# A change to a kernel

A Trainium2 kernel in Tile. Each change is traced through the code before it is run; then its result is given, and at the end why.

## The inputs

The reference program's inputs, by name, type and shape:

~~~text
L0_attn_a_x: float32 [1, 1024, 512]
L0_attn_a_wq: float32 [512, 512]
L0_attn_a_wk: float32 [512, 512]
L0_attn_a_wv: float32 [512, 512]
L0_attn_a_wo: float32 [512, 512]
L0_attn_b_Wq: float32 [4096, 512]
L0_attn_b_Wk: float32 [1024, 512]
L0_attn_b_Wv: float32 [1024, 512]
L0_attn_b_Wo: float32 [512, 4096]
L0_attn_b_q_norm_w: float32 [128]
L0_attn_b_k_norm_w: float32 [128]
L0_ffn_W_base: float32 [512, 512]
L0_ffn_b_base: float32 [512]
L0_ffn_W_router: float32 [8, 512]
L0_ffn_lora_A: float32 [8, 16, 512]
L0_ffn_lora_B: float32 [8, 512, 16]
~~~

## The kernel

This version passes the check below. Parts that the changes do not touch are left out, as marked.

~~~python
import math
from contextlib import ExitStack
import concourse.bass as bass
import concourse.tile as tile
from concourse import mybir
from concourse.masks import make_identity
from concourse._compat import with_exitstack
F32 = mybir.dt.float32
BF16 = mybir.dt.bfloat16
AF = mybir.ActivationFunctionType
ALU = mybir.AluOpType
AX = mybir.AxisListType
PSUM = bass.MemoryType.PSUM
P = 128
T = 1024
NT = T // P
C = 512
KC = C // P
QC = 512
NQC = T // QC
LN_EPS = 1e-5
NEG = -(2.0**100)
HA = 32
DA = C // HA
PADA = 32
NCA = HA * PADA // P
HB = 32
HKV = 8
GRP = HB // HKV
DB = 128
B = 32
RMS_EPS = 1e-6
E = 8
R = 16
ER = E * R
LORA_SCALE = 32.0 / 16.0
def alibi_slopes(n_heads):
    start = 2 ** (-(2 ** (-(math.log2(n_heads) - 3))))
    return [start * start**i for i in range(n_heads)]
def interleave(*gens):
    live = list(gens)
    while live:
        for g in list(live):
            try:
                next(g)
            except StopIteration:
                live.remove(g)
class Block:
    def __init__(self, ctx, tc, x_in):
        self.tc, self.nc = tc, tc.nc
        nc = self.nc
        cp = self.cp = ctx.enter_context(tc.tile_pool(name="const", bufs=1))
        self.sm = ctx.enter_context(tc.tile_pool(name="small", bufs=4))
        self.rank = cp.tile([P, NT // 2, E], F32, tag="rank", name="rank")
        self.x = [cp.tile([P, C], F32, tag=f"x{i}", name=f"x{i}") for i in range(NT)]
# ... lines 56 to 58 left out
        self.ident = cp.tile([P, P], F32, tag="ident", name="ident")
        make_identity(nc, self.ident)
        self.mhalf = cp.tile([P, NT * GRP], F32, tag="mhalf", name="mhalf")
# ... lines 62 to 65 left out
    def rsqrt(self, out, in_, shape):
        n = math.prod(shape)
        e = self.mhalf[:, :n]
        if len(shape) == 2:
            e = e.rearrange("p (a b) -> p a b", b=shape[1])
        self.nc.gpsimd.tensor_tensor(out, in_, e, ALU.pow)
    def transpose4(self, tp, srcs, name, tag="tp"):
        ps = tp.tile([P, 4, P], F32, tag=tag, name=f"tp_{name}")
        for j, s in enumerate(srcs):
            self.nc.tensor.transpose(ps[:, j, :], s, self.ident)
        return ps
    def normalized(self, i, xn, name, in_order=False, scalar=False):
        nc, sm = self.nc, self.sm
        st = sm.tile([P, 6], F32, tag="ln_st", name=f"st_{name}{i}")
# ... lines 80 to 82 left out
        mv = sm.tile([P, 2], F32, tag="ln_mv", name=f"mv_{name}{i}")
        nc.vector.bn_aggr(mv, st)
        ve = sm.tile([P, 1], F32, tag="ln_ve", name=f"ve_{name}{i}")
        nc.vector.tensor_scalar_add(ve, mv[:, 1:2], LN_EPS)
        rs = sm.tile([P, 1], F32, tag="ln_rs", name=f"rs_{name}{i}")
        self.rsqrt(rs, ve, [1])
        if scalar:
            mb = sm.tile([P, 1], F32, tag="ln_mb", name=f"mb_{name}{i}")
# ... lines 91 to 95 left out
    def channels(self, xn, dst, tp, name, tag="tp"):
        ps = self.transpose4(tp, [xn[:, k * P : (k + 1) * P] for k in range(KC)], name, tag)
        self.nc.scalar.copy(dst, ps)
    def attention_a(self, ctx_pool, wqT, wkT, wvT, rot, midway, tail):
        nc, tc = self.nc, self.tc
        xnT = ctx_pool.tile([P, NT, KC, P], F32, tag="o", name="xnTa")
        xnTs = [xnT[:, i] for i in range(NT)]
        with ExitStack() as ctx:
            ap = ctx.enter_context(tc.tile_pool(name="a_qkv", bufs=1))
            qT = ap.tile([P, NCA, T], F32, tag="qT", name="qT")
            kT = ap.tile([P, NCA, T], F32, tag="kT", name="kT")
            v_p = ap.tile([P, NT, HA + 1, DA + 1], F32, tag="v_p", name="v_p")
            nc.gpsimd.memset(v_p[:, :, :HA, DA : DA + 1], 1.0)
            nc.gpsimd.memset(v_p[:, :, HA, :], 0.0)
            ps_s = ctx.enter_context(tc.tile_pool(name="a_s", bufs=7, space=PSUM))
            ps_o = ctx.enter_context(tc.tile_pool(name="a_o", bufs=1, space=PSUM))
            pt = ctx.enter_context(tc.tile_pool(name="a_pt", bufs=5))
            work = ctx.enter_context(tc.tile_pool(name="a_x", bufs=4))
            project_qk, project_v = self.project_a(ap, pt, work, ps_s, xnTs, qT, kT, v_p, wqT, wkT, wvT, rot)
            return self.attend_a(ctx_pool, pt, work, ps_s, ps_o, qT, kT, v_p, project_qk, project_v, midway, tail)
    def project_a(self, ap, pt, work, ps_s, xnTs, qT, kT, v_p, wqT, wkT, wvT, rot):
        nc = self.nc
        w = {}
        def load(n, src, queue):
            w[n] = pt.tile([P, KC, C], F32, tag="p", name=f"w{n}")
            queue.dma_start(w[n], src.rearrange("(k p) n -> p k n", p=P))
        load("q", wqT, nc.scalar)
        rt = ap.tile([P, 4, NT], F32, tag="rot", name="rot_sb")
# ... lines 124 to 131 left out
        for n, fill in (("q", 0.0), ("k", 1.0)):
            t = pt.tile([P, 2, HA, PADA], F32, tag="p", name=f"r{n}")
            nc.gpsimd.memset(t[:, :, :, DA : DA + 1], fill)
            nc.gpsimd.memset(t[:, :, :, DA + 1 : PADA], 0.0)
            rows[n] = [t[:, a] for a in range(2)]
        def project(i, n):
            ps = ps_s.tile([P, C], F32, tag="s", name=f"pj_{n}{i}")
            for kc in range(KC):
                nc.tensor.matmul(ps, lhsT=xnTs[i][:, kc, :], rhs=w[n][:, kc, :], start=(kc == 0), stop=(kc == KC - 1))
            return ps
        def rotate(i, n, r, ps):
            cos, sin = rt[:, r, i : i + 1], rt[:, r + 1, i : i + 1]
            xs = work.tile([P, C], F32, tag="w", name=f"xs_{n}{i}")
            nc.scalar.activation(xs, ps, AF.Copy, scale=sin)
            pv = ps.rearrange("p (h d two) -> p h d two", d=DA // 2, two=2)
            sv = xs.rearrange("p (h d two) -> p h d two", d=DA // 2, two=2)
            dv = rows[n][i % 2][:, :, :DA].rearrange("p h (d two) -> p h d two", two=2)
            nc.vector.scalar_tensor_tensor(dv[:, :, :, 0], pv[:, :, :, 0], cos, sv[:, :, :, 1], ALU.mult, ALU.subtract)
            nc.vector.scalar_tensor_tensor(dv[:, :, :, 1], pv[:, :, :, 1], cos, sv[:, :, :, 0], ALU.mult, ALU.add)
        def to_rows(i, n, dst):
            for c0 in range(0, NCA, 4):
                src = [rows[n][i % 2][:, (c0 + c) * 4 : (c0 + c + 1) * 4, :].rearrange("p h d -> p (h d)") for c in range(4)]
                ps = self.transpose4(ps_s, src, f"a{n}{i}_{c0}", tag="s")
                copy = nc.scalar.copy if c0 else nc.vector.tensor_copy
                copy(dst[:, c0 : c0 + 4, i * P : (i + 1) * P], ps)
        pending = []
        def project_qk():
            def layernorm(i):
                return self.normalized(i, work.tile([P, C], F32, tag="xn", name=f"xn_a{i}", bufs=3), "a", in_order=True)
            def columns(i, xn):
                self.channels(xn, xnTs[i], ps_s, f"a{i}", tag="s")
            columns(0, layernorm(0))
            xn = layernorm(1)
            for i in range(NT):
                ps = project(i, "q")
                nxt = layernorm(i + 2) if i + 2 < NT else None
                rotate(i, "q", 2, ps)
                if i + 1 < NT:
                    columns(i + 1, xn)
                xn = nxt
                rotate(i, "k", 0, project(i, "k"))
                while pending:
                    to_rows(*pending.pop(0))
                pending.extend([(i, "q", qT), (i, "k", kT)])
                yield
        def project_v():
            for i in range(NT):
                ps = project(i, "v")
                while pending:
                    to_rows(*pending.pop(0))
                nc.scalar.copy(v_p[:, i, :HA, :DA], ps.rearrange("p (h d) -> p h d", d=DA))
                yield
        return project_qk(), project_v()
    def attend_a(self, ctx_pool, pt, work, ps_s, ps_o, qT, kT, v_p, project_qk, project_v, midway, tail):
        nc, tc = self.nc, self.tc
        HC = P // PADA
        with ExitStack() as ctx:
            cp = ctx.enter_context(tc.tile_pool(name="a_c", bufs=1))
            qk = ctx.enter_context(tc.tile_pool(name="a_qk", bufs=2))
            o_sb = []
            next(project_qk)
            mask = cp.tile([P, QC], BF16, tag="mask", name="mask")
            nc.gpsimd.memset(mask, 0.0)
            nc.gpsimd.affine_select(
                out=mask, in_=mask, compare_op=ALU.is_ge, fill=NEG, base=QC - P, pattern=[[-1, QC]], channel_multiplier=1
            )
            identb = cp.tile([P, P], BF16, tag="identb", name="identb")
            make_identity(nc, identb)
            maskT = cp.tile([P, P], BF16, tag="maskT", name="maskT")
            nc.gpsimd.memset(maskT, 0.0)
            nc.gpsimd.affine_select(
                out=maskT, in_=maskT, compare_op=ALU.is_ge, fill=NEG, base=0, pattern=[[1, P]], channel_multiplier=-1
            )
            by_rows = [[(3, 0)], [(2, 0), (0, 0)], [(1, 0)], [(4, 0)], [(5, 0)], [(6, 0)], [(7, 0)]]
            by_rows += [[(7, 1)], [(6, 1), (4, 1)], [(5, 1)]]
            by_cols = [[(0, 0)], [(0, 1), (0, 3)], [(0, 2)], [(1, 0)], [(1, 1)], [(1, 2)], [(1, 3)]]
            by_cols += [[(1, 4)], [(1, 5), (1, 7)], [(1, 6)]]
            NP = len(by_rows)
            negs, parts, outs = {}, {}, {}
            def neg(c, half):
                if (c, half) not in negs:
                    negs[c, half] = qk.tile([P, HC, NT // 2], F32, tag="neg", name=f"neg{c}_{half}", bufs=3)
                return negs[c, half]
            def v_cols(b, h):
                return v_p[:, b].rearrange("p h d -> p (h d)")[:, h * (DA + 1) : h * (DA + 1) + PADA]
            def rows_of(j):
                return slice(j * PADA, (j + 1) * PADA)
            def placed(pieces, width):
                at = 0
                for x in pieces:
                    yield *x, at, at + width(*x)
                    at += width(*x)
            def row_pieces(n):
                return list(placed(by_rows[n], lambda i, kc: min(QC, (i + 1) * P - kc * QC)))
            def col_pieces(n):
                return list(placed(by_cols[n], lambda qc, b: min(QC, (qc + 1) * QC - b * P)))
            def on_diagonal(qc, b):
                return b * P >= qc * QC
            def row_scores(c, n, heads, made):
                for j in heads:
                    made[j] = ps_s.tile([P, QC], F32, tag="s", name=f"s{c}_{n}_{j}")
                for i, kc, at, end in row_pieces(n):
                    for j in heads:
                        nc.tensor.matmul(
                            made[j][:, at:end],
                            lhsT=qT[rows_of(j), c, i * P : (i + 1) * P],
                            rhs=kT[rows_of(j), c, kc * QC : kc * QC + end - at],
                            start=True,
                            stop=True,
                        )
                        yield
            def maxima(c, n, heads, made):
                for j in heads:
                    for i, kc, at, end in row_pieces(n):
                        s, w = made[j][:, at:end], end - at
                        if i >= NT // 2 and kc == 0:
                            if (c, i) not in parts:
                                parts[c, i] = qk.tile([P, HC], F32, tag="part", name=f"part{c}_{i}", bufs=8)
                            nc.vector.tensor_reduce(parts[c, i][:, j : j + 1], s, AX.X, ALU.max, negate=True)
                            continue
                        junk = work.tile([P, QC], F32, tag="w", name=f"junk{c}_{i}_{j}")
                        nc.vector.tensor_tensor_reduce(
                            out=junk[:, :w],
                            in0=s,
                            in1=mask[:, QC - w :],
                            scale=-1.0,
                            scalar=parts[c, i][:, j : j + 1] if kc else -NEG,
                            op0=ALU.add,
                            op1=ALU.min,
                            accum_out=neg(c, i // 4)[:, j, i % 4 : i % 4 + 1],
                        )
            def with_maxima(c, half):
                rows = HC * NT // 2
                ps = ps_s.tile([P, QC], F32, tag="s", name=f"tp_m{c}{half}")[:rows, :P]
                nc.tensor.transpose(ps, neg(c, half).rearrange("p h i -> p (h i)"), self.ident)
                t = qk.tile([P, P], F32, tag="negT", name=f"negT{c}_{half}")[:rows, :]
                nc.scalar.copy(t, ps)
                for j in range(HC):
                    row = j * PADA + DA
                    nc.sync.dma_start(
                        qT[row : row + 1, c, half * QC : (half + 1) * QC].rearrange("o (i t) -> o i t", t=P),
                        t[j * NT // 2 : (j + 1) * NT // 2, :],
                    )
            def col_scores(c, n, heads, made):
                pieces = col_pieces(n)
                for j in heads:
                    made[j] = ps_s.tile([P, QC], F32, tag="s", name=f"sT{c}_{n}_{j}")
                for x, (qc, b, at, end) in enumerate(pieces):
                    for j in heads:
                        nc.tensor.matmul(
                            made[j][:, at:end],
                            lhsT=kT[rows_of(j), c, b * P : (b + 1) * P],
                            rhs=qT[rows_of(j), c, (qc + 1) * QC - (end - at) : (qc + 1) * QC],
                            start=x == 0,
                            stop=x == len(pieces) - 1 and not on_diagonal(qc, b),
                        )
                        yield
            def exponentials(n, heads, made, p):
                pieces = col_pieces(n)
                end = pieces[-1][-1]
                if on_diagonal(*pieces[0][:2]):
                    step = pieces[-1][2] // P or 1
                    mask = maskT.unsqueeze(1).to_broadcast([P, len(pieces), P])
                    for j in heads:
                        to = made[j].rearrange("p (a k) -> p a k", k=P)[:, : (len(pieces) - 1) * step + 1 : step, :]
                        nc.tensor.matmul(to, lhsT=identb, rhs=mask, start=False, stop=True)
                for j in heads:
                    nc.scalar.activation(p[:, j, :end], made[j][:, :end], AF.Exp)
            def product(c, n, p):
                first, last = n in (0, 3), n in (2, NP - 1)
                pieces = col_pieces(n)
                qc, middle = pieces[0][0], pieces[-1][-1] // 2
                if first:
                    outs[c, qc] = ps_o.tile([P, QC], F32, tag="o", name=f"oT{c}_{qc}")
                o = outs[c, qc]
                for lo, hi in ((0, middle), (middle, 2 * middle)):
                    for _, b, at, end in pieces:
                        x0, x1 = max(lo, at), min(hi, end)
                        for j in range(HC if x0 < x1 else 0):
                            nc.tensor.matmul(
                                o[rows_of(j), QC - end + x0 : QC - end + x1],
                                lhsT=v_cols(b, c * HC + j),
                                rhs=p[:, j, x0:x1],
                                start=first and x0 == 0,
                                stop=last and x1 == 2 * middle,
                            )
                    yield
                if not last:
                    return
                oT = work.tile([P, QC], F32, tag="w", name=f"oTs{c}_{qc}")
                nc.scalar.copy(oT, o)
                later.append(lambda: normalize(c, qc, oT))
            def normalize(c, qc, oT):
                if not o_sb:
                    o = ctx_pool.tile([P, NT, C], F32, tag="o", name="o")
                    o_sb.extend(o[:, i] for i in range(NT))
                ps = self.transpose4(ps_s, [oT[:, i * P : (i + 1) * P] for i in range(4)], f"o{c}{qc}", tag="s")
                pv = ps.rearrange("p a (h d) -> p a h d", d=PADA)
                os = qk.tile([P, 4, HC, DA + 1], F32, tag="os", name=f"os{c}_{qc}")
                nc.scalar.copy(os, pv[:, :, :, : DA + 1])
                rs = qk.tile([P, 4, HC], F32, tag="rs", name=f"rsa{c}_{qc}")
                nc.vector.reciprocal(rs, os[:, :, :, DA])
                for a in range(4):
                    nc.gpsimd.tensor_tensor(
                        o_sb[qc * 4 + a][:, c * HC * DA : (c + 1) * HC * DA].rearrange("p (h d) -> p h d", d=DA),
                        os[:, a, :, :DA],
                        rs[:, a, :].unsqueeze(2).to_broadcast([P, HC, DA]),
                        ALU.mult,
                    )
            def drain(gens):
                gens = list(gens)
                while gens:
                    for g in list(gens):
                        try:
                            next(g)
                        except StopIteration:
                            gens.remove(g)
            later = []
            pending = []
            def step(rc, cc, n):
                p, made, madeT = None, {}, {}
                due = list(later)
                later.clear()
                if cc is not None:
                    p = pt.tile([P, HC, QC], F32, tag="p", name=f"p{cc}_{n}")
                    pending.append((cc, n, p))
                turns = product(*pending.pop(0)) if len(pending) > 2 else iter(())
                both = rc is not None and cc is not None
                for half in range(2 if both else 1):
                    rows, cols = (2 * half, 2 * half + 1), (2 - 2 * half, 3 - 2 * half)
                    if not both:
                        rows = cols = range(HC)
                    gens = []
                    if cc is not None:
                        gens.append(col_scores(cc, n, cols, madeT))
                    if rc is not None:
                        gens.append(row_scores(rc, n, rows, made))
                    drain(gens)
                    if rc is not None:
                        maxima(rc, n, rows, made)
                    if cc is not None:
                        exponentials(n, cols, madeT, p)
                    while due:
                        due.pop(0)()
                    next(turns, None)
                drain([turns])
                if rc is not None and n == 4:
                    later.append(lambda: with_maxima(rc, 0))
                if cc is not None and n == 0:
                    later.append(lambda: with_maxima(cc, 1))
            for i in range(1, NT):
                next(project_qk)
                if i > NT // 2:
                    step(0, None, i - NT // 2 - 1)
            for n in range(NT // 2 - 1, NP):
                next(project_v)
                step(0, None, n)
            for _ in project_v:
                pass
            for c in range(NCA):
                if c == NCA // 2:
                    midway()
                for n in range(NP):
                    step(c + 1 if c + 1 < NCA else None, c, n)
            for item in pending:
                drain([product(*item)])
            tail(o_sb, ps_s, work, later)
        return o_sb
    FFN_SMALL = KC * (E + ER) + 2 * C
    def load_ffn(self, pool, queue, tags, w_baseT, w_rhT, lora_B, b_base):
        w = {}
        small = pool.tile([P, self.FFN_SMALL], F32, tag=tags[0], name="w_small")
        r = KC * (E + ER)
        w["rh"] = small[:, :r].rearrange("p (k n) -> p k n", k=KC)
        w["B"], w["b"] = small[:, r : r + C], small[:, r + C :]
        queue.dma_start(w["rh"], w_rhT.rearrange("(k p) n -> p k n", p=P))
        w["base"] = pool.tile([P, KC, C], F32, tag=tags[1], name="w_base")
        queue.dma_start(w["base"], w_baseT.rearrange("(k p) n -> p k n", p=P))
        queue.dma_start(w["B"], lora_B)
        queue.dma_start(w["b"], b_base.partition_broadcast(P))
        self.ffn_w = w
    def ffn(self, name, before, after, lag):
        nc, tc, w = self.nc, self.tc, self.ffn_w
        H = NT // 2
        with ExitStack() as ctx:
            work = ctx.enter_context(tc.tile_pool(name=f"{name}_w", bufs=4))
            keep = ctx.enter_context(tc.tile_pool(name=f"{name}_k", bufs=NT))
            rp = ctx.enter_context(tc.tile_pool(name=f"{name}_r", bufs=2))
            tp = ctx.enter_context(tc.tile_pool(name=f"{name}_t", bufs=2, space=PSUM))
            ps_r = ctx.enter_context(tc.tile_pool(name=f"{name}_pr", bufs=2, space=PSUM))
            ps_m = ctx.enter_context(tc.tile_pool(name=f"{name}_pm", bufs=4, space=PSUM))
            xns, xnTs, lrs, gs, gTs = {}, {}, {}, {}, {}
            for half in range(2):
                lrs[half] = rp.tile([P, H, E + ER], F32, tag="lr", name=f"lr_{name}{half}")
            def rows(i):
                xns[i] = self.normalized(i, work.tile([P, C], F32, tag="xn", name=f"xn_{name}{i}"), name, scalar=True)
                nc.gpsimd.tensor_tensor(self.x[i], self.x[i], w["b"], ALU.add)
            def columns(i):
                xnT = xnTs[i] = keep.tile([P, KC, P], F32, tag="xnT", name=f"xnT_{name}{i}")
                self.channels(xns[i], xnT, tp, f"{name}{i}")
            def router(i):
                ps = ps_r.tile([P, E + ER], F32, tag="pr", name=f"pr_{name}{i}")
                for kc in range(KC):
                    nc.tensor.matmul(ps, lhsT=xnTs[i][:, kc, :], rhs=w["rh"][:, kc, :], start=(kc == 0), stop=(kc == KC - 1))
                nc.scalar.copy(lrs[i // H][:, i % H, :], ps)
                if i % H == H - 1:
                    route(i // H)
            def route(half):
                lr = lrs[half]
                n = f"{name}{half}"
                def small(t):
                    return rp.tile([P, H, E], F32, tag=t, name=f"{t}_{n}")
                def one(t):
                    return rp.tile([P, H], F32, tag=t, name=f"{t}_{n}")
                def wide(t):
                    return t.unsqueeze(2).to_broadcast([P, H, E])
                logits = lr[:, :, :E]
                mx, sh, p = one("mx"), small("sh"), small("p")
                nc.vector.tensor_reduce(mx, logits, AX.X, ALU.max)
                nc.vector.tensor_sub(sh, logits, wide(mx))
                nc.scalar.activation(p, sh, AF.Exp)
# ... lines 453 to 456 left out
                def pick(q, k):
                    top, eq, fm, hot = one(f"top{k}"), small(f"eq{k}"), one(f"fm{k}"), small(f"hot{k}")
                    nc.vector.tensor_reduce(top, q, AX.X, ALU.max)
                    nc.vector.tensor_tensor(eq, q, wide(top), ALU.is_equal)
                    nc.vector.tensor_mul(eq, eq, self.rank)
                    nc.vector.tensor_reduce(fm, eq, AX.X, ALU.max)
                    nc.vector.tensor_tensor(hot, eq, wide(fm), ALU.is_equal)
                    return top, hot
                top1, hot1 = pick(p, 1)
                p2 = small("p2")
# ... lines 467 to 474 left out
                g = gs[half] = rp.tile([P, H, ER], F32, tag="g", name=f"g_{n}")
                for a in range(H):
                    nc.vector.tensor_tensor(
                        g[:, a, :].rearrange("p (e r) -> p e r", r=R),
                        lr[:, a, E:].rearrange("p (e r) -> p e r", r=R),
                        wt[:, a, :].unsqueeze(2).to_broadcast([P, E, R]),
                        ALU.mult,
                    )
            def weighted(half):
                ps = self.transpose4(tp, [gs[half][:, a, :] for a in range(H)], f"g_{name}{half}")
                gT = gTs[half] = rp.tile([ER, H, P], F32, tag="gT", name=f"gT_{name}{half}")
                nc.vector.tensor_copy(gT, ps)
            def back(i):
                ps = ps_m.tile([P, C], F32, tag="pm", name=f"pm_{name}{i}")
                for kc in range(KC):
                    nc.tensor.matmul(ps, lhsT=xnTs[i][:, kc, :], rhs=w["base"][:, kc, :], start=(kc == 0), stop=False)
                nc.tensor.matmul(ps, lhsT=gTs[i // H][:, i % H, :], rhs=w["B"], start=False, stop=True)
                nc.vector.tensor_add(self.x[i], self.x[i], ps)
                after(i, tp)
# ... lines 494 to 510 left out
    def attention_b(self, ctx, wo_pool, WqT, WkT, WvT, WoT, qw, kw, xnT, missing, ffn_weights):
        nc, tc, sm = self.nc, self.tc, self.sm
        slopes = alibi_slopes(HB)
        otp = ctx.enter_context(tc.tile_pool(name="b_ot", bufs=5))
        ptp = ctx.enter_context(tc.tile_pool(name="b_pt", bufs=1))
        cp = ctx.enter_context(tc.tile_pool(name="b_c", bufs=1))
        work = ctx.enter_context(tc.tile_pool(name="b_x", bufs=2))
        wp = ctx.enter_context(tc.tile_pool(name="b_w", bufs=1))
        oTs = {}
        def project_o(g, wo, heads, ps_m, tag):
            for t in range(NT):
                ps = ps_m.tile([P, C], F32, tag=tag, name=f"wo{g}_{heads[0]}_{t}")
                for h in heads:
                    nc.tensor.matmul(
                        ps, lhsT=oTs[g, h][:, t * P : (t + 1) * P], rhs=wo[:, h, :], start=(h == heads[0]), stop=(h == heads[-1])
                    )
                    if h < heads[-1]:
                        yield
                nc.vector.tensor_add(self.x[t], self.x[t], ps)
                yield
        with ExitStack() as ctx:
            kvp = ctx.enter_context(tc.tile_pool(name="b_kv", bufs=2))
            qp = ctx.enter_context(tc.tile_pool(name="b_q", bufs=5))
            pp = ctx.enter_context(tc.tile_pool(name="b_p", bufs=4))
            ps_o = ctx.enter_context(tc.tile_pool(name="b_o", bufs=1, space=PSUM))
            ps_s = ctx.enter_context(tc.tile_pool(name="b_s", bufs=2, space=PSUM))
            ps_m = ctx.enter_context(tc.tile_pool(name="b_m", bufs=2, space=PSUM))
            def load_qkv(g):
                wkv = wp.tile([P, self.FFN_SMALL], F32, tag="wkv", name=f"wkv{g}")
                wkv = wkv[:, : KC * 2 * DB].rearrange("p (k n d) -> p k n d", k=KC, n=2)
                for n, src in enumerate((WkT, WvT)):
                    nc.sync.dma_start(wkv[:, :, n, :], src[:, g * DB : (g + 1) * DB].rearrange("(k p) n -> p k n", p=P))
                wq = wp.tile([P, KC, GRP * DB], F32, tag="wq", name=f"wq{g}")
                nc.sync.dma_start(wq, WqT[:, g * GRP * DB : (g + 1) * GRP * DB].rearrange("(k p) n -> p k n", p=P))
                return wq, wkv
            def load_o(g):
                wo = wo_pool.tile([P, GRP, C], F32, tag="wo", name=f"wo{g}")
                nc.sync.dma_start(wo, WoT[g * GRP * DB : (g + 1) * GRP * DB, :].rearrange("(h p) n -> p h n", p=P))
                return wo
            wq, wkv = load_qkv(0)
            rel = cp.tile([P, T], F32, tag="rel", name="rel")
# ... lines 552 to 555 left out
            qw_sb = cp.tile([P, 1], F32, tag="qw", name="qw_sb")
            nc.sync.dma_start(qw_sb, qw.rearrange("(p o) -> p o", o=1))
            ones = cp.tile([P, B], F32, tag="ones", name="ones")
            nc.gpsimd.memset(ones, 1.0)
            kw_sb = cp.tile([P, 1], F32, tag="kw", name="kw_sb")
            nc.sync.dma_start(kw_sb, kw.rearrange("(p o) -> p o", o=1))
            kTs, vs, qTs, rqs = {}, {}, {}, {}
            def project_kv(g, wkv):
                v_all = vs[g] = kvp.tile([P, T // B, DB], F32, tag="va", name=f"va{g}")
                kT = kTs[g] = kvp.tile([P, T], F32, tag="kT", name=f"kT{g}")
                for half in range(2):
                    k_sb = kvp.tile([P, 4, DB], F32, tag="k", name=f"k{g}_{half}")
                    v_sb = kvp.tile([P, 4, DB], F32, tag="v", name=f"v{g}_{half}")
                    ssq = sm.tile([P, 4], F32, tag="ssq", name=f"ssq{g}_{half}")
                    for a in range(4):
                        i = 4 * half + a
                        ps = ps_m.tile([P, 2, DB], F32, tag="m", name=f"kv{g}_{i}")
# ... lines 573 to 580 left out
                        sq = work.tile([P, DB], F32, tag="ksq", name=f"ksq{g}_{i}")
# ... lines 582 to 589 left out
                    rk = sm.tile([P, 4], F32, tag="rk", name=f"rk{g}_{half}")
# ... lines 591 to 596 left out
            def k_columns(g, half, k_sb, kT):
                ps = self.transpose4(ps_m, [k_sb[:, a, :] for a in range(4)], f"k{g}{half}", tag="m")
                nc.scalar.activation(
                    kT[:, half * QC : (half + 1) * QC], ps.rearrange("p a b -> p (a b)"), AF.Copy, scale=kw_sb
                )
            def project_q(g, wq):
# ... lines 603 to 605 left out
                for hh in range(GRP):
                    qT = qp.tile([P, T], F32, tag="qT", name=f"qT{g}_{hh}")
                    qTs[g].append(qT)
                    rqs[g].append(sm.tile([P, NT], F32, tag="rq", name=f"rq{g}_{hh}", bufs=6))
                    for qc in range(NQC):
                        cols = slice(qc * QC, (qc + 1) * QC)
                        ps = ps_m.tile([P, QC], F32, tag="m", name=f"pq{g}_{hh}_{qc}")
# ... lines 613 to 620 left out
                        if qc == 0:
                            sq = work.tile([P, T], F32, tag="w", name=f"qsq{g}_{hh}", bufs=1)
# ... lines 623 to 629 left out
            def sum_squares(g, hh, squares):
                rq = rqs[g][hh]
                st = ps_m.tile([P, QC], F32, tag="m", name=f"st{g}_{hh}")[:, : NT * B]
                for a, sq in enumerate(squares.rearrange("p (i a c) -> a p i c", a=P // B, c=B)):
                    nc.tensor.matmul(
                        st[a * B : (a + 1) * B, :].rearrange("p (i c) -> p i c", c=B), lhsT=ones, rhs=sq, start=True, stop=True
                    )
                by_token = work.tile([P, NT, B], F32, tag="st", name=f"by{g}_{hh}", bufs=1)
                nc.vector.transpose(by_token.rearrange("p i c -> p (i c)"), st)
                s2 = slopes[g * GRP + hh] ** 2
                nc.vector.tensor_scalar(rq, by_token[:, :, 0], s2, DB * RMS_EPS * s2, ALU.mult, ALU.add)
                self.rsqrt(rq, rq, [NT])
            def softmax(g, hh, i):
# ... lines 643 to 646 left out
                p = pp.tile([P, T], F32, tag="p", name=f"p{n}")
                for lo in range(0, w, QC):
                    hi = min(lo + QC, w)
                    s = ps_s.tile([P, QC], F32, tag="s", name=f"s{n}_{lo}")[:, : hi - lo]
# ... lines 651 to 655 left out
                nm = sm.tile([P, 1], F32, tag="nm", name=f"nm{n}")
                nc.vector.tensor_reduce(nm, p[:, :w], AX.X, ALU.max, negate=True)
                nc.vector.tensor_scalar_mul(nm, nm, slope)
                ss = sm.tile([P, 1], F32, tag="ss", name=f"ss{n}")
                nc.scalar.activation(p[:, :w], p[:, :w], AF.Exp, bias=nm, scale=slope, accum_out=ss)
                rs = sm.tile([P, 1], F32, tag="rs", name=f"rs{n}")
# ... lines 662 to 664 left out
            JS = 5
            JT = NT - JS
            NB = P // B
            PT = ptp.tile([P, (NT - 1) * JS + 1, P], F32, tag="pT", name="pT")
            TT = ptp.tile([P, GRP, (JT - 1) * JT + 1, P], F32, tag="tT", name="tT")
            def columns(hh, p, i):
                m = min(JS, i + 1)
                nc.vector.transpose(
                    PT[:, i : i + (NT - 1) * (m - 1) + 1 : NT - 1, :], p[:, : m * P].rearrange("p (j k) -> p j k", k=P)
                )
                m = i + 1 - JS
                if m > 0:
                    at = i - JS
                    nc.vector.transpose(
                        TT[:, hh, at : at + (JT - 1) * (m - 1) + 1 : JT - 1, :],
                        p[:, JS * P : (JS + m) * P].rearrange("p (j k) -> p j k", k=P),
                    )
            def by_groups(g, o, cols, js, moving):
                for j in js:
                    for b in range(NB):
                        for a in range(NB):
                            rows = slice(a * B, (a + 1) * B)
                            nc.tensor.matmul(
                                cols(o[:, a], j),
                                lhsT=vs[g][rows, j * NB + b, :],
                                rhs=moving(j, rows, slice(b * B, (b + 1) * B)),
                                start=(j == js[0] and b == 0),
                                stop=(j == js[-1] and b == NB - 1),
                            )
            def queries(t, i0, i1):
                return t[:, i0 * P : i1 * P].rearrange("p (i a c) -> p a i c", a=NB, c=B)
            def product(g, hh, i0, i1):
                n = i1 - i0
                o = ps_o.tile([P, NB, QC], F32, tag="o", name=f"o{g}_{hh}_{i0}")
                by_groups(
                    g,
                    o,
                    lambda o, j: o[:, max(j - i0, 0) * B : n * B],
                    range(min(JS, i1)),
                    lambda j, rows, ks: PT[rows, (NT - 1) * j + max(j, i0) : (NT - 1) * j + i1, ks],
                )
                if (g, hh) not in oTs:
                    oTs[g, hh] = otp.tile([P, T], F32, tag="oT", name=f"oT{g}_{hh}")
                nc.scalar.copy(queries(oTs[g, hh], i0, i1), o[:, :, : n * B].rearrange("p a (i c) -> p a i c", c=B))
            def product_rest(g, heads):
                n, h0 = len(heads), heads[0]
                o = ps_o.tile([P, NB, QC], F32, tag="o", name=f"or{g}_{h0}")
# ... lines 712 to 722 left out
            def in_turn(*gens):
                for g in gens:
                    yield from g
            LAG = 2
# ... lines 727 to 734 left out
            SHARE = [24, 34, 42, 54, 62, 70, 42, 42]
# ... lines 736 to 752 left out
            for g in range(HKV):
                last = g == HKV - 1
                parts = []
                if not last:
                    wq, wkv = load_qkv(g + 1)
                    parts.append(project_kv(g + 1, wkv))
                    parts.append(project_q(g + 1, wq))
                if g:
                    parts.insert(-1, project_o(g - 1, wo, heads, ps_m, "m"))
                fill = in_turn(*parts)
                units = 72 if g else 40
                done = share = 0
                for hh in range(GRP):
                    if g and hh == 2:
                        if last:
                            for _ in fill:
                                pass
                        wo = load_o(g)
                        if last:
                            fill = project_o(g, wo, heads[:2], ps_m, "m")
                    for at, i in enumerate(range(NT) if last and hh == GRP - 1 else down):
                        p = softmax(g, hh, i)
                        n = hh * NT + at + 1
                        if not last:
                            share += SHARE[i]
                            due = units * share // (GRP * sum(SHARE))
                        elif hh < 2:
                            due = max(0, (n - 2) * 32 // 14)
                        else:
                            due = 32 + max(0, 16 * (n - 19) // 13)
                        while done < due:
                            next(fill, None)
                            done += 1
                            if done == 2:
                                while owed:
                                    owed.pop(0)()
                        pending.append((g, hh, i, p))
                        if len(pending) > LAG:
                            finish(*pending.pop(0))
                    if last and hh == GRP - 1:
                        for item in pending:
                            next(fill, None)
                            finish(*item)
                for _ in fill:
                    pass
                if g == HKV - 2:
                    self.load_ffn(wp, nc.sync, ("wkv", "wq"), *ffn_weights)
        def remaining(ps_m):
            units = project_o(HKV - 1, wo, heads[2:], ps_m, "pm")
            for _ in range(NT):
                for _ in heads[2:]:
                    next(units)
                yield
        return remaining
@with_exitstack
def hybrid_block_kernel(
# ... lines 809 to 827 left out
):
    nc = tc.nc
    blk = Block(ctx, tc, x)
    ao = ctx.enter_context(tc.tile_pool(name="a_out", bufs=1))
    wo = ao.tile([P, KC, C], F32, tag="wo", name="a_wo")
    def gather(o, i, work, tp, wtag, tag):
        ps = blk.transpose4(tp, [o[i][:, k * P : (k + 1) * P] for k in range(KC)], f"ao{i}", tag)
        oT = work.tile([P, KC * P], F32, tag=wtag, name=f"aoT{i}").rearrange("p (k t) -> p k t", t=P)
        nc.vector.tensor_copy(oT, ps)
        return oT
    def out_projection(i, oT, ps_m, tag):
        pm = ps_m.tile([P, C], F32, tag=tag, name=f"pm_ao{i}")
        for kc in range(KC):
            nc.tensor.matmul(pm, lhsT=oT[:, kc, :], rhs=wo[:, kc, :], start=(kc == 0), stop=(kc == KC - 1))
        nc.vector.tensor_add(blk.x[i], blk.x[i], pm)
    def tail(o, ps, work, later):
        oTs = [gather(o, i, work, ps, "w", "s") for i in range(2)]
        out_projection(0, oTs[0], ps, "s")
        while later:
            later.pop(0)()
        out_projection(1, oTs[1], ps, "s")
    weights = [w_baseT, w_rhT, lora_B, b_base]
    f_ctx = ExitStack()
    fw = f_ctx.enter_context(tc.tile_pool(name="ffn_w1", bufs=1))
    def midway():
        nc.gpsimd.dma_start(wo, a_woT.rearrange("(k p) n -> p k n", p=P))
        blk.load_ffn(fw, nc.gpsimd, ("small", "base"), *weights)
    o = blk.attention_a(ao, a_wqT, a_wkT, a_wvT, rot, midway, tail)
    def projected(work, tp, ps_m):
        yield
        yield
        oT = gather(o, 2, work, tp, "oT", "tp")
        for i in range(2, NT):
            nxt = gather(o, i + 1, work, tp, "oT", "tp") if i + 1 < NT else None
            out_projection(i, oT, ps_m, "pm")
            oT = nxt
            yield
    xnT, xn = [], []
    def normalize(i, tp):
        if not xnT:
            xnT.append(ao.tile([P, KC, T], F32, tag="o", name="xnTb"))
            xn.append(ao.tile([P, KC, C], F32, tag="wo", name="xnb"))
        blk.normalized(i, xn[0][:, i % KC, :], "b")
        if i > 1:
            channels(i - 2, tp)
    def channels(i, tp, tag="tp"):
        blk.channels(xn[0][:, i % KC, :], xnT[0][:, :, i * P : (i + 1) * P], tp, f"b{i}", tag)
    def missing(n, pool, tag):
        if n < 2:
            channels(NT - 2 + n, pool, tag)
    blk.ffn("f1", projected, normalize, lag=1)
    f_ctx.close()
    rest = blk.attention_b(ctx, ao, b_WqT, b_WkT, b_WvT, b_WoT, b_qw, b_kw, xnT[0], missing, weights)
    blk.ffn(
        "f2",
        lambda work, tp, ps_m: rest(ps_m),
        lambda i, tp: nc.sync.dma_start(out[0, i * P : (i + 1) * P, :], blk.x[i]),
        lag=2,
    )
_OUTS = [((1, T, C), "float32")]
def _rotation():
    import numpy as np
    exponents = (np.arange(0, DA, 2) // DA).astype(np.float32)
    freqs = 1.0 / np.power(np.float32(1000.0), exponents)
    assert (freqs == 1.0).all()
    t = np.arange(T, dtype=np.float64)
    s = DA**-0.5
    rows = np.stack([np.cos(t), np.sin(t), s * np.cos(t), s * np.sin(t)])
    return np.ascontiguousarray(rows.reshape(4, NT, P).transpose(2, 0, 1).astype(np.float32))
def kernel(**inputs):
    import numpy as _np
# ... lines 899 to 920 left out
    }
    nc = _bacc.Bacc("TRN2", target_bir_lowering=False, num_devices=1)
    arrays, args = {}, []
    for name, a in given.items():
        a = _np.ascontiguousarray(a)
        arrays[f"in_{name}_dram"] = a
        args.append(nc.dram_tensor(f"in_{name}_dram", a.shape, _mybir.dt.from_np(a.dtype), kind="ExternalInput").ap())
    for n, (shape, dtype) in enumerate(_OUTS):
        dt = _mybir.dt.from_np(_np.dtype(dtype))
        args.append(nc.dram_tensor(f"out_{n}_dram", shape, dt, kind="ExternalOutput").ap())
    with _tile.TileContext(nc) as tc:
        hybrid_block_kernel(tc, *args)
    r = _run(nc, [arrays], core_ids=[0])
    return r.results[0]["out_0_dram"]
~~~

## The check

Each version is built for the chip and then run in the instruction-level simulator with its race detector on. The run must end, and the outputs must be finite and agree with the reference within bounds. A version can fail by a data race, a semaphore race, a deadlock, NaN or inf, wrong values, a read of memory that it has not written, or a refusal by the build. The simulator fills memory that was never written with NaN and refuses most reads of bytes that still belong to an earlier tile. Tile gives a tile its slot at its first write; tiles of one tag take their slots in the order in which the code first writes them, while other ready work may be reordered; a deadlock over slots is found when the kernel is built.

## Change 1, to the kernel above

~~~diff
--- before.py
+++ after.py
@@ -202,11 +202,22 @@
             nc.gpsimd.affine_select(
                 out=maskT, in_=maskT, compare_op=ALU.is_ge, fill=NEG, base=0, pattern=[[1, P]], channel_multiplier=-1
             )
-            by_rows = [[(3, 0)], [(2, 0), (0, 0)], [(1, 0)], [(4, 0)], [(5, 0)], [(6, 0)], [(7, 0)]]
-            by_rows += [[(7, 1)], [(6, 1), (4, 1)], [(5, 1)]]
-            by_cols = [[(0, 0)], [(0, 1), (0, 3)], [(0, 2)], [(1, 0)], [(1, 1)], [(1, 2)], [(1, 3)]]
-            by_cols += [[(1, 4)], [(1, 5), (1, 7)], [(1, 6)]]
-            NP = len(by_rows)
+            up_rows = [[(3, 0)], [(2, 0), (0, 0)], [(4, 0)], [(5, 0)], [(1, 0), (5, 1)], [(6, 0)], [(7, 0)], [(7, 1)]]
+            up_rows += [[(6, 1), (4, 1)]]
+            down_rows = [[(4, 0)], [(5, 0)], [(6, 0)], [(7, 0)], [(7, 1)], [(6, 1), (4, 1)], [(1, 0), (5, 1)], [(3, 0)]]
+            down_rows += [[(2, 0), (0, 0)]]
+            def diagonal(qc):
+                return [(qc, 4 * qc + a, a * P, (a + 1) * P) for a in range(4)]
+            def beside(qc, *blocks):
+                return [(qc, 4 * qc + a, (a + 1) * P, QC) for a in blocks]
+            full = [[(1, b, 0, QC)] for b in range(4)]
+            up_cols = [diagonal(0), beside(0, 0, 2), beside(0, 1), *full, diagonal(1), beside(1, 0, 2), beside(1, 1)]
+            down_cols = [*full, diagonal(1), beside(1, 0, 2), beside(1, 1) + beside(0, 1), diagonal(0), beside(0, 0, 2)]
+            def by_rows(c):
+                return up_rows if c in (0, NCA - 1) else down_rows
+            def by_cols(c):
+                return down_cols if c < NCA - 1 else up_cols
+            NP = len(down_rows)
             negs, parts, outs = {}, {}, {}
             def neg(c, half):
                 if (c, half) not in negs:
@@ -221,16 +232,14 @@
                 for x in pieces:
                     yield *x, at, at + width(*x)
                     at += width(*x)
-            def row_pieces(n):
-                return list(placed(by_rows[n], lambda i, kc: min(QC, (i + 1) * P - kc * QC)))
-            def col_pieces(n):
-                return list(placed(by_cols[n], lambda qc, b: min(QC, (qc + 1) * QC - b * P)))
-            def on_diagonal(qc, b):
-                return b * P >= qc * QC
+            def row_pieces(c, n):
+                return list(placed(by_rows(c)[n], lambda i, kc: min(QC, (i + 1) * P - kc * QC)))
+            def col_pieces(c, n):
+                return list(placed(by_cols(c)[n], lambda qc, b, x0, x1: x1 - x0))
             def row_scores(c, n, heads, made):
                 for j in heads:
                     made[j] = ps_s.tile([P, QC], F32, tag="s", name=f"s{c}_{n}_{j}")
-                for i, kc, at, end in row_pieces(n):
+                for i, kc, at, end in row_pieces(c, n):
                     for j in heads:
                         nc.tensor.matmul(
                             made[j][:, at:end],
@@ -242,7 +251,7 @@
                         yield
             def maxima(c, n, heads, made):
                 for j in heads:
-                    for i, kc, at, end in row_pieces(n):
+                    for i, kc, at, end in row_pieces(c, n):
                         s, w = made[j][:, at:end], end - at
                         if i >= NT // 2 and kc == 0:
                             if (c, i) not in parts:
@@ -273,54 +282,59 @@
                         t[j * NT // 2 : (j + 1) * NT // 2, :],
                     )
             def col_scores(c, n, heads, made):
-                pieces = col_pieces(n)
+                pieces = col_pieces(c, n)
+                masked = pieces[0][:4] in diagonal(pieces[0][0])
                 for j in heads:
                     made[j] = ps_s.tile([P, QC], F32, tag="s", name=f"sT{c}_{n}_{j}")
-                for x, (qc, b, at, end) in enumerate(pieces):
+                for x, (qc, b, x0, x1, at, end) in enumerate(pieces):
                     for j in heads:
                         nc.tensor.matmul(
                             made[j][:, at:end],
                             lhsT=kT[rows_of(j), c, b * P : (b + 1) * P],
-                            rhs=qT[rows_of(j), c, (qc + 1) * QC - (end - at) : (qc + 1) * QC],
+                            rhs=qT[rows_of(j), c, qc * QC + x0 : qc * QC + x1],
                             start=x == 0,
-                            stop=x == len(pieces) - 1 and not on_diagonal(qc, b),
+                            stop=x == len(pieces) - 1 and not masked,
                         )
                         yield
-            def exponentials(n, heads, made, p):
-                pieces = col_pieces(n)
+            def exponentials(c, n, heads, made, p):
+                pieces = col_pieces(c, n)
                 end = pieces[-1][-1]
-                if on_diagonal(*pieces[0][:2]):
-                    step = pieces[-1][2] // P or 1
+                if pieces[0][:4] in diagonal(pieces[0][0]):
                     mask = maskT.unsqueeze(1).to_broadcast([P, len(pieces), P])
                     for j in heads:
-                        to = made[j].rearrange("p (a k) -> p a k", k=P)[:, : (len(pieces) - 1) * step + 1 : step, :]
+                        to = made[j].rearrange("p (a k) -> p a k", k=P)
                         nc.tensor.matmul(to, lhsT=identb, rhs=mask, start=False, stop=True)
                 for j in heads:
                     nc.scalar.activation(p[:, j, :end], made[j][:, :end], AF.Exp)
             def product(c, n, p):
-                first, last = n in (0, 3), n in (2, NP - 1)
-                pieces = col_pieces(n)
-                qc, middle = pieces[0][0], pieces[-1][-1] // 2
-                if first:
-                    outs[c, qc] = ps_o.tile([P, QC], F32, tag="o", name=f"oT{c}_{qc}")
-                o = outs[c, qc]
+                pieces = col_pieces(c, n)
+                middle = pieces[-1][-1] // 2
+                steps = by_cols(c)
                 for lo, hi in ((0, middle), (middle, 2 * middle)):
-                    for _, b, at, end in pieces:
-                        x0, x1 = max(lo, at), min(hi, end)
-                        for j in range(HC if x0 < x1 else 0):
+                    for qc, b, x0, _, at, end in pieces:
+                        p0, p1 = max(lo, at), min(hi, end)
+                        if p0 >= p1:
+                            continue
+                        first = (c, qc) not in outs
+                        if first:
+                            outs[c, qc] = ps_o.tile([P, QC], F32, tag="o", name=f"oT{c}_{qc}")
+                        last = p1 == end and b == [x[1] for y in steps for x in y if x[0] == qc][-1] and all(
+                            x[0] != qc for y in steps[n + 1 :] for x in y
+                        )
+                        o = outs[c, qc]
+                        for j in range(HC):
                             nc.tensor.matmul(
-                                o[rows_of(j), QC - end + x0 : QC - end + x1],
+                                o[rows_of(j), x0 + p0 - at : x0 + p1 - at],
                                 lhsT=v_cols(b, c * HC + j),
-                                rhs=p[:, j, x0:x1],
-                                start=first and x0 == 0,
-                                stop=last and x1 == 2 * middle,
+                                rhs=p[:, j, p0:p1],
+                                start=first,
+                                stop=last,
                             )
+                        if last:
+                            oT = work.tile([P, QC], F32, tag="w", name=f"oTs{c}_{qc}")
+                            nc.scalar.copy(oT, o)
+                            later.append([0, lambda qc=qc, oT=oT: normalize(c, qc, oT)])
                     yield
-                if not last:
-                    return
-                oT = work.tile([P, QC], F32, tag="w", name=f"oTs{c}_{qc}")
-                nc.scalar.copy(oT, o)
-                later.append(lambda: normalize(c, qc, oT))
             def normalize(c, qc, oT):
                 if not o_sb:
                     o = ctx_pool.tile([P, NT, C], F32, tag="o", name="o")
@@ -348,10 +362,14 @@
                             gens.remove(g)
             later = []
             pending = []
+            def due():
+                for x in list(later):
+                    x[0] -= 1
+                    if x[0] < 0:
+                        later.remove(x)
+                        x[1]()
             def step(rc, cc, n):
                 p, made, madeT = None, {}, {}
-                due = list(later)
-                later.clear()
                 if cc is not None:
                     p = pt.tile([P, HC, QC], F32, tag="p", name=f"p{cc}_{n}")
                     pending.append((cc, n, p))
@@ -370,15 +388,14 @@
                     if rc is not None:
                         maxima(rc, n, rows, made)
                     if cc is not None:
-                        exponentials(n, cols, madeT, p)
-                    while due:
-                        due.pop(0)()
+                        exponentials(cc, n, cols, madeT, p)
+                    due()
                     next(turns, None)
                 drain([turns])
-                if rc is not None and n == 4:
-                    later.append(lambda: with_maxima(rc, 0))
-                if cc is not None and n == 0:
-                    later.append(lambda: with_maxima(cc, 1))
+                if rc is not None:
+                    for half in range(2):
+                        if n == max(m for m, y in enumerate(by_rows(rc)) for x in y if x[0] // 4 == half):
+                            later.append([0, lambda half=half: with_maxima(rc, half)])
             for i in range(1, NT):
                 next(project_qk)
                 if i > NT // 2:
@@ -387,13 +404,14 @@
                 next(project_v)
                 step(0, None, n)
             for _ in project_v:
-                pass
+                due()
             for c in range(NCA):
                 if c == NCA // 2:
                     midway()
-                for n in range(NP):
+                for n in range(len(by_cols(c))):
                     step(c + 1 if c + 1 < NCA else None, c, n)
             for item in pending:
+                due()
                 drain([product(*item)])
             tail(o_sb, ps_s, work, later)
         return o_sb
@@ -844,7 +862,7 @@
         oTs = [gather(o, i, work, ps, "w", "s") for i in range(2)]
         out_projection(0, oTs[0], ps, "s")
         while later:
-            later.pop(0)()
+            later.pop(0)[1]()
         out_projection(1, oTs[1], ps, "s")
     weights = [w_baseT, w_rhT, lora_B, b_base]
     f_ctx = ExitStack()
~~~

### Trace

1. Diff by hunk.
- Tables: `by_rows`/`by_cols` become functions of c; `NP` is 9. Column pieces carry `(qc, b, x0, x1)`.
- `row_pieces(c, n)`, `col_pieces(c, n)`; `on_diagonal` is gone.
- `row_scores`, `maxima`: index by c (tags "s", "w", "neg", "part").
- `col_scores`, `exponentials`: q slice `qc * QC + x0 : qc * QC + x1`; mask over the whole bank of a diagonal step.
- `product`: creates and closes `outs[c, qc]` per piece (tag "o", one bank); `oT` in tag "w".
- `due()`: counted entries in `later`; `with_maxima` triggered at computed steps.
- Driver loops, and `tail` calling `later.pop(0)[1]()`.

2. Are the lengths consistent? NCA = 32*32/128 = 8, HC = 4. `up_rows` has 8 + 1 = 9 entries, `down_rows` 8 + 1 = 9. `down_cols` is 4 full, diagonal(1), two beside entries, diagonal(0), beside(0,0,2): 9. `up_cols` is 3 + 4 + 3 = 10. For c = 0..6 the loop runs 9 steps, so all row steps of c+1 run. At c = 7 it runs 10 with `rc` None, so no row index 9 is taken. The counts fit.

3. Widths against a 512-column bank. Rows: (2,0)+(0,0) = 384+128; (1,0)+(5,1) = 256+256; (6,1)+(4,1) = 384+128; the others 512. Columns: diagonal 4*128; beside(q,0,2) = 384+128; beside(1,1)+beside(0,1) = 256+256; beside(0,1) alone 256. None exceeds a bank. `placed` calls `width(*x)` with four values, matching `lambda qc, b, x0, x1`.

4. Is every causal block covered once? For qc=0: the diagonals give blocks 0..3; beside gives block 0 on 128..512, block 1 on 256..512, block 2 on 384..512; block 3 has only its diagonal. qc=1 adds full blocks 0..3. Complete, no duplicates, in both orders.

5. Masking. `pieces[0][:4] in diagonal(...)`: beside(0,1) gives (0,1,256,512) against (0,1,128,256), so no match; full (1,0,0,512) does not match because diagonal(1) has b = 4..7. In a diagonal step all four 128-column pieces lie on the diagonal and `to` is [P,4,P], the shape of the broadcast `maskT`. Its `start=False` adds, since the score pieces set the bits. Only x == 0 starts; by the Trainium skill's PSUM page that clears the bits of the whole bank in the written quadrants, and later pieces overwrite where the bit is clear. M is 128, so all quadrants are cleared. The scores are right.

6. Could row scores read qT or kT before they are written? In the `range(1, NT)` loop, trip i runs `to_rows` for i-1. i=5: blocks 0..4 ready, step 0 needs query 3 and keys 0..3. i=6: (2,0),(0,0). i=7: blocks 0..6 ready, step 2 needs query 4. Step 3's `next(project_v)` drains block 7, before (5,0), and the first kc=1 piece comes at step 4. All reads follow writes.

7. `parts[c, i]` before use: up_rows (5,0) at 3 then (5,1) at 4; (6,0) and (7,0) at 5 and 6, before 7 and 8; (4,0) at 2. down_rows has (4..7,0) at 0..3, before 4..6. Each exists. Every `neg(c, half)` has its four columns: half 0 from i = 3,2,0,1; half 1 from 5,7,6,4, in either order.

8. Is the maximum row put into qT after the last row score that needs zero there, and before the first column score? The trigger is the last n with `x[0] // 4 == half`. up_rows: half 0 at 4, half 1 at 8. down_rows: half 1 at 6, half 0 at 8.
- c=0: half 0 runs in step 5's `due()`. Half 1 is appended after step 8; `next(project_v)` was taken for n=3..8, 6 of 8 yields, so the final loop body runs twice and its first `due()` takes it. Column step 0 (qc=1) is later.
- c=1 (middle): half 1 runs in step 7 of c=0's loop. Half 0 is appended after step 8 and runs in step 0 of the next loop; qc=0 first appears at column step 6.
- c=7: half 0 runs in step 5 during c=6, and diagonal(0) comes at step 0 of c=7; half 1 runs in that step 0, and qc=1 first comes at step 3.
Every write precedes its reader in code, and Tile orders the qT accesses.

9. `product` with one "o" bank: can qc=1 and qc=0 overlap? down_cols step 6, middle 256: the first trip takes (1,5,256,512,0,256): p1 = 256 = end, the last block listed for qc=1 is 5, and steps 7, 8 have no qc=1, so `last` holds and `nc.scalar.copy(oT, o)` is issued. The second trip takes (0,1,256,512,256,512), is `first`, and opens the new tile after that copy. At step 4 b=5 also matches the block, but steps 5, 6 still hold qc=1, so it does not close early. qc=0 closes at step 8 on b=2 with p1=512, not at b=0. Up: qc=0 closes at step 2 on b=1 (p1=256), qc=1 at step 9. Single open accumulator throughout.

10. Bits in that bank. For qc=0 in the down order the first matmul covers columns 256..512 with `start=first` for each j, clearing the quadrant's bits over all 512 columns. diagonal(0) then overwrites 0..256 and adds to 256..512. For c=7, diagonal(0)'s first 128 columns start, and b=1 and later find clear bits. Offsets: `x0 + p0 - at` gives 128+p0 for beside(.,0), 384 for piece b=2 at 384. All columns are written before the copy.

11. Does running `normalize` within the step that made `oT` break anything? product(c,6) runs at step 8; its first trip appends, and the second half's `due()` follows. It is coded after the copy. Slots: `oT` takes one of four "w", and junk tiles need only VectorE to finish reductions whose scores are already issued. PSUM: four score tiles plus one for the transpose is five of seven. "neg" holds at most two at the c=6 to 7 change, with three slots; p holds three of five. No waiting cycle appears.

12. Closures: the lambdas bind `half=half`, `qc=qc, oT=oT`; `rc` and `c` belong to their own calls. `step` no longer has a local `due`, so the name reaches the function. `later.remove(x)` on two-element lists is fine.

13. The end: two pending items remain, (7,8) and (7,9). normalize(7,0) comes from product(7,2) at step 4 and runs by step 5, before `tail` gathers rows 0 and 1. normalize(7,1) is the one entry left for `tail`, which now indexes `[1]`. The later gathers of rows 2 and 3 also belong to qc=0; rows 4..7 follow normalize(7,1).

14. Operands: no new engine pairing or dtype; `o[rows_of(j), ...]` stays on one quadrant, and in `normalize` GpSimd still reads only SBUF tiles `os` and `rs`. The left-out parts (project_a partly among them) do not carry the changed indices.

15. Weighing: no fault was met. The riskiest new access is the mid-step change of the single "o" bank at down step 6, closed by `nc.scalar.copy(oT, o)` issued before the second trip's `outs[c, qc] = ps_o.tile(...)` is written. Next is the maximum row for c=0 half 1, closed by `due()` in the `project_v` loop. The version is expected to pass.

Verdict before the run: it passes the check (chance of passing: 91 in 100).

### Result

The version passed the check. It also gave the right result on a Trainium2 chip.

## Why change 1 passed

A near version produced NaN or inf:

~~~text
NonfiniteError: dt.float32@sT0_0_0_880_set:[[512, 128], [1, 512]]_acted has 32 nonfinite elements, 0.048828125%
~~~

From that version to this one (the hunks that bear on the fault; 6 others are left out):

~~~diff
--- before.py
+++ after.py
@@ -196,9 +196,27 @@
                 out=mask, in_=mask, compare_op=ALU.is_ge, fill=NEG, base=QC - P, pattern=[[-1, QC]], channel_multiplier=1
             )
-            by_rows = [[(3, 0)], [(2, 0), (0, 0)], [(1, 0)], [(4, 0)], [(5, 0)], [(6, 0)], [(7, 0)]]
-            by_rows += [[(7, 1)], [(6, 1), (4, 1)], [(5, 1)]]
-            by_cols = [[(0, 0)], [(0, 1), (0, 3)], [(0, 2)], [(1, 0)], [(1, 1)], [(1, 2)], [(1, 3)]]
-            by_cols += [[(1, 4)], [(1, 5), (1, 7)], [(1, 6)]]
-            NP = len(by_rows)
+            identb = cp.tile([P, P], BF16, tag="identb", name="identb")
+            make_identity(nc, identb)
+            maskT = cp.tile([P, P], BF16, tag="maskT", name="maskT")
+            nc.gpsimd.memset(maskT, 0.0)
+            nc.gpsimd.affine_select(
+                out=maskT, in_=maskT, compare_op=ALU.is_ge, fill=NEG, base=0, pattern=[[1, P]], channel_multiplier=-1
+            )
+            up_rows = [[(3, 0)], [(2, 0), (0, 0)], [(4, 0)], [(5, 0)], [(1, 0), (5, 1)], [(6, 0)], [(7, 0)], [(7, 1)]]
+            up_rows += [[(6, 1), (4, 1)]]
+            down_rows = [[(4, 0)], [(5, 0)], [(6, 0)], [(7, 0)], [(7, 1)], [(6, 1), (4, 1)], [(1, 0), (5, 1)], [(3, 0)]]
+            down_rows += [[(2, 0), (0, 0)]]
+            def diagonal(qc):
+                return [(qc, 4 * qc + a, a * P, (a + 1) * P) for a in range(4)]
+            def beside(qc, *blocks):
+                return [(qc, 4 * qc + a, (a + 1) * P, QC) for a in blocks]
+            full = [[(1, b, 0, QC)] for b in range(4)]
+            up_cols = [diagonal(0), beside(0, 0, 2), beside(0, 1), *full, diagonal(1), beside(1, 0, 2), beside(1, 1)]
+            down_cols = [*full, diagonal(1), beside(1, 0, 2), beside(1, 1) + beside(0, 1), diagonal(0), beside(0, 0, 2)]
+            def by_rows(c):
+                return up_rows if c in (0, NCA - 1) else down_rows
+            def by_cols(c):
+                return down_cols if c < NCA - 1 else up_cols
+            NP = len(down_rows)
             negs, parts, outs = {}, {}, {}
             def neg(c, half):
@@ -267,58 +283,57 @@
                     )
             def col_scores(c, n, heads, made):
-                pieces = col_pieces(n)
+                pieces = col_pieces(c, n)
+                masked = pieces[0][:4] in diagonal(pieces[0][0])
                 for j in heads:
                     made[j] = ps_s.tile([P, QC], F32, tag="s", name=f"sT{c}_{n}_{j}")
-                for qc, b, at, end in pieces:
+                for x, (qc, b, x0, x1, at, end) in enumerate(pieces):
                     for j in heads:
                         nc.tensor.matmul(
                             made[j][:, at:end],
                             lhsT=kT[rows_of(j), c, b * P : (b + 1) * P],
-                            rhs=qT[rows_of(j), c, (qc + 1) * QC - (end - at) : (qc + 1) * QC],
-                            start=True,
-                            stop=True,
+                            rhs=qT[rows_of(j), c, qc * QC + x0 : qc * QC + x1],
+                            start=x == 0,
+                            stop=x == len(pieces) - 1 and not masked,
                         )
                         yield
-            def exponentials(n, heads, made, p):
-                pieces = col_pieces(n)
+            def exponentials(c, n, heads, made, p):
+                pieces = col_pieces(c, n)
                 end = pieces[-1][-1]
+                if pieces[0][:4] in diagonal(pieces[0][0]):
+                    mask = maskT.unsqueeze(1).to_broadcast([P, len(pieces), P])
+                    for j in heads:
+                        to = made[j].rearrange("p (a k) -> p a k", k=P)
+                        nc.tensor.matmul(to, lhsT=identb, rhs=mask, start=False, stop=True)
                 for j in heads:
                     nc.scalar.activation(p[:, j, :end], made[j][:, :end], AF.Exp)
-                if on_diagonal(*pieces[0][:2]):
-                    for _, _, at, _ in pieces:
-                        seen = p[:, heads[0] : heads[-1] + 1, at : at + P]
-                        nc.gpsimd.affine_select(
-                            out=seen,
-                            in_=seen,
-                            compare_op=ALU.is_ge,
-                            fill=0.0,
-                            base=0,
-                            pattern=[[0, len(heads)], [1, P]],
-                            channel_multiplier=-1,
+            def product(c, n, p):
+                pieces = col_pieces(c, n)
+                middle = pieces[-1][-1] // 2
+                steps = by_cols(c)
+                for lo, hi in ((0, middle), (middle, 2 * middle)):
+                    for qc, b, x0, _, at, end in pieces:
+                        p0, p1 = max(lo, at), min(hi, end)
+                        if p0 >= p1:
+                            continue
+                        first = (c, qc) not in outs
+                        if first:
+                            outs[c, qc] = ps_o.tile([P, QC], F32, tag="o", name=f"oT{c}_{qc}")
+                        last = p1 == end and b == [x[1] for y in steps for x in y if x[0] == qc][-1] and all(
+                            x[0] != qc for y in steps[n + 1 :] for x in y
                         )
-            def product(c, n, p):
-                first, last = n in (0, 3), n in (2, NP - 1)
-                pieces = col_pieces(n)
-                qc, middle = pieces[0][0], pieces[-1][-1] // 2
-                if first:
-                    outs[c, qc] = ps_o.tile([P, QC], F32, tag="o", name=f"oT{c}_{qc}")
-                o = outs[c, qc]
-                for lo, hi in ((0, middle), (middle, 2 * middle)):
-                    for _, b, at, end in pieces:
-                        x0, x1 = max(lo, at), min(hi, end)
-                        for j in range(HC if x0 < x1 else 0):
+                        o = outs[c, qc]
+                        for j in range(HC):
                             nc.tensor.matmul(
-                                o[rows_of(j), QC - end + x0 : QC - end + x1],
+                                o[rows_of(j), x0 + p0 - at : x0 + p1 - at],
                                 lhsT=v_cols(b, c * HC + j),
-                                rhs=p[:, j, x0:x1],
-                                start=first and x0 == 0,
-                                stop=last and x1 == 2 * middle,
+                                rhs=p[:, j, p0:p1],
+                                start=first,
+                                stop=last,
                             )
+                        if last:
+                            oT = work.tile([P, QC], F32, tag="w", name=f"oTs{c}_{qc}")
+                            nc.scalar.copy(oT, o)
+                            later.append([0, lambda qc=qc, oT=oT: normalize(c, qc, oT)])
                     yield
-                if not last:
-                    return
-                oT = work.tile([P, QC], F32, tag="w", name=f"oTs{c}_{qc}")
-                nc.scalar.copy(oT, o)
-                later.append(lambda: normalize(c, qc, oT))
             def normalize(c, qc, oT):
                 if not o_sb:
~~~

The easiest place to break is the diagonal score bank. The row maximum carried into `qT` covers visible keys only, so a masked score minus that maximum can be large and its exponential infinite. `exponentials` keeps this finite: `nc.tensor.matmul(to, lhsT=identb, rhs=mask, start=False, stop=True)` adds `NEG` to masked positions before `AF.Exp`. Change 1 re-derives which banks get it, by `pieces[0][:4] in diagonal(pieces[0][0])`. Each diagonal block sits in `diagonal(qc)`, whose four 128-column pieces fill the bank, so `maskT` covers all of them. Only `x == 0` has `start`, so the later pieces do not clear the bits on which that add relies (the Trainium skill's PSUM page).

The near version ran `AF.Exp` first and zeroed the masked part of `p` afterwards with `nc.gpsimd.affine_select`. Its message names `sT0_0_0`, the column scores of c=0, n=0, j=0, which there is piece (0, 0), a diagonal one, as `acted`. The count of 32 is 32 of 128*512 = 65536. The message does not say which elements; masked ones are likely. The deciding rule, that a non-finite result of an activation fails even if overwritten later, comes from the check and the message. Whether the near version's final output would be right on a chip is not run.

The trace in hindsight. Step 5 decided the masking: the diagonal test matches only `diagonal(qc)` entries, and `to` and `maskT` agree in shape. It did not say that the add must precede `AF.Exp` so that masked scores cannot overflow, which is what the near version shows. Steps 8 and 9 recount: triggers at n = 4 and 8 for `up_rows`, 6 and 8 for `down_rows`; the bank changes hands at down step 6. The pass bears out step 11's finding that no waiting cycle over slots appears, since such a deadlock is found when the kernel is built. Step 14 notes the left-out part of `project_a` without resting a verdict on it.

To carry over. When a change regroups causal score blocks under a maximum taken over visible keys only, check that every diagonal block is masked before its exponential, since zeroing afterwards still leaves infinities on the way.
